# A change to a kernel

A Trainium2 kernel in raw Bass. Each change is traced through the code before it is run; then its result is given, and at the end why.

## The inputs

The reference program's inputs, by name, type and shape:

~~~text
x: float32 [2, 256, 512]
ctx_4096: float32 [2, 512, 512]
mask_1x1xSxS2_ff0: float32 [1, 1, 256, 512]
L0_xattn_x1_scale: float32 [1]
L0_xattn_x1_zp: float32 [1]
L0_xattn_x2_scale: float32 [1]
L0_xattn_x2_zp: float32 [1]
L0_ffn_w1: int32 [5504, 64]
L0_ffn_s1: float32 [11008]
L0_ffn_w2: int32 [5504, 64]
L0_ffn_s2: float32 [11008]
L0_ffn_w3: int32 [5504, 64]
L0_ffn_s3: float32 [11008]
L1_xattn_q_proj_w: float32 [4096, 512]
L1_xattn_k_proj_w: float32 [1024, 512]
L1_xattn_v_proj_w: float32 [1024, 512]
L1_xattn_o_proj_w: float32 [512, 4096]
L1_xattn_q_norm_w: float32 [128]
L1_xattn_k_norm_w: float32 [128]
L1_ffn_gate_w: float32 [8, 512]
L1_ffn_gate_b: float32 [8]
L1_ffn_expert_w: float32 [8, 512, 512]
L1_ffn_expert_b: float32 [8, 512]
~~~

## The kernel

This version passes the check below. Parts that the changes do not touch are left out, as marked.

~~~python
# ... lines 1 to 3 stand in the diff
ALU = mybir.AluOpType
ACT = mybir.ActivationFunctionType
AX = mybir.AxisListType
F32 = mybir.dt.float32
F16 = mybir.dt.float16
BF16 = mybir.dt.bfloat16
I32 = mybir.dt.int32
P = 128
B, S, S2, D = 2, 256, 512, 512
T = B * S // P
C = D // P
KT = S2 // P
HEADS, KV, HD = 32, 8, 128
REP = HEADS // KV
G = KV * B
QT = S // P
GROUP = 64
HIDDEN = 1376
HT = -(-HIDDEN // P)
EXPERTS = 8
EPS = 1e-5
Q_BANKS = [0, 1, 4, 5]
STEPS = EXPERTS + T - 1
SC_IOTA, SC_BEFORE, SC_PLACE, SC_TILE8, SC_N, SC_N8 = 0, 512, 640, 644, 648, 648 + STEPS
SC_COLS = SC_N8 + STEPS
CROSS_BANKS = [6, 7, 2, 3]
V_BANKS = [[0, 1, 4, 5], [0, 1, 2, 3]]
TURN_BANKS = {1: [6, 7, 4, 5], 2: [4, 5, 6, 7], 3: [4, 5, 6, 7]}
START_PIECES = [[], [], [(2, [0, 1, 2, 3])], [], [(3, [0, 1])], [(3, [2])], [(3, [3])], []]
# ... lines 33 to 38 stand in the diff
MID = 128.0
BIG = 3.0e38
WV, WQ, WO = 4, 6, 14
ITEMS = 30
ITEM = 2048
FFN_INT, FFN_SC = 1024, 1536
def kernel_program(nc, x_in, stream, nat_in, ffn_int, ffn_scale, mask_in, small_in, shift_in, ident_in, bias_in, sort_in, out):
    with ExitStack() as ctx:
        def sem(name):
            return ctx.enter_context(nc.semaphore(name))
        arena = ctx.enter_context(nc.sbuf_tensor("arena", [P, 204 * 256], F32))
        def at(kib, n, dtype):
            words = n if dtype in (F32, I32) else n // 2
            a = arena[:, kib * 256:kib * 256 + words]
            return a if dtype == F32 else a.bitcast(dtype)
        x_res = at(0, T * D, F32).rearrange("p (t d) -> p t d", t=T)
        xn = at(8, T * D, F32).rearrange("p (t d) -> p t d", t=T)
# ... lines 56 to 82 left out
        q1 = at(192, T * D, BF16).rearrange("p (t n) -> p t n", t=T)
# ... lines 84 to 94 left out
        q_all = at(124, 2 * G * REP * S, F16)
# ... lines 96 to 104 left out
        sort_c = at(120, SC_COLS, F32)
        xs_hi = at(124, C * 512, F16).rearrange("p (c n) -> p c n", c=C)
        xs_lo = at(128, C * 512, F16).rearrange("p (c n) -> p c n", c=C)
        ys = at(132, T * D, F32)
        ys_hi = at(140, T * D, F16).rearrange("p (t d) -> p t d", t=T)
        ys_lo = at(144, T * D, F16).rearrange("p (t d) -> p t d", t=T)
        perm = at(188, T * 512, F16).rearrange("p (t n) -> p t n", t=T)
        permT = at(192, T * 512, F16).rearrange("p (t n) -> p t n", t=T)
        ident_h = at(196, P, F16)
        before = at(197, P, BF16)
        oneT = at(198, T * P, F16)[0:EXPERTS, :].rearrange("e (t n) -> e t n", t=T)
        bias_f = at(200, D, F32)[0:EXPERTS, :]
        bias_hl = [at(202, D, F16)[0:EXPERTS, :], at(203, D, F16)[0:EXPERTS, :]]
# ... lines 118 to 124 stand in the diff
        eps = sb("eps", [P, 1], F32)
        eps_q = sb("eps_q", [P, 1], F32)
        cst = sb("cst", [P, 12], F32)
        gate_hi = sb("gate_hi", [P, C * EXPERTS], F16)
        gate_lo = sb("gate_lo", [P, C * EXPERTS], F16)
        ln_st = sb("ln_st", [P, T, 6], F32)
        ln_mv = sb("ln_mv", [P, T, 2], F32)
        ln_sd = sb("ln_sd", [P, T], F32)
        ln_r = sb("ln_r", [P, T], F32)
        row_sum = sb("row_sum", [P, T], F32)
        row_term = sb("row_term", [P, T], F32)
        table = sb("table", [P, 2], F32)
        sumsq = sb("sumsq", [P, 2, REP], F32)
# ... lines 138 to 150 stand in the diff
        starts = at(151, EXPERTS + 1, F32)
        passed = at(152, EXPERTS - 1, F32)
        step_e = at(153, STEPS, F32)
        step_key = at(154, STEPS, F32)
        tile_key = at(155, T, F32)
        step_mask = at(156, STEPS, F32)
        step_e_int = at(157, STEPS, I32)
        compare = at(158, STEPS * EXPERTS, F32)
        bank = [ctx.enter_context(nc.psum_tensor(f"bank{i}", [P, 512], F32)) for i in range(8)]
        const_in = sem("const_in")
        eps_set = sem("eps_set")
        x_loaded = sem("x_loaded")
        start_in = [sem(f"start_in{c}") for c in range(C)]
# ... lines 164 to 210 left out
        w13_cut_hi = sem("w13_cut_hi")
        w13_cut_lo = sem("w13_cut_lo")
        w2_cut_hi = sem("w2_cut_hi")
        w2_cut_lo = sem("w2_cut_lo")
        ab_done = sem("ab_done")
        silu_a = sem("silu_a")
        h_ready = sem("h_ready")
        h_cut_hi = sem("h_cut_hi")
        h_cut_lo = sem("h_cut_lo")
        ffn_tile = sem("ffn_tile")
        ffn_out = sem("ffn_out")
        scored = sem("scored")
# ... lines 223 to 229 stand in the diff
        pv_done = sem("pv_done")
        o_hi = sem("o_hi")
        o_lo = sem("o_lo")
        o_group = sem("o_group")
        o_out = sem("o_out")
        logits = sem("logits")
        chosen = sem("chosen")
        choice_turned = sem("choice_turned")
        choice_T = sem("choice_T")
        sort_loaded = sem("sort_loaded")
        xn_hi_cut = sem("xn_hi_cut")
        xn_lo_cut = sem("xn_lo_cut")
# ... lines 242 to 257 left out
        def wait(eng, s, count):
            if not (isinstance(count, int) and count <= 0):
                eng.wait_ge(s, count)
        def chunks(a):
            return a.rearrange("p (c n) -> p c n", c=C)
        def q_part(g, lo, at_, n):
            return q_all[:, bass.ds(g * (2 * REP * S) + lo * (REP * S) + at_, n)]
# ... lines 265 to 271 left out
        def _(sp):
            def load_item(r, slot):
                sp.wait_ge(cut_lo, 2 * C if isinstance(r, int) and r < 4 else C * (r - 1))
                sp.dma_start(ring[:, slot, :], stream[r]).then_inc(ring_in[slot], 16)
            def load_ffn(j, par):
                wait(sp, w2_scaled, j - 1)
# ... lines 278 to 285 left out
            sp.dma_start(ident[:], ident_in).then_inc(const_in, 16)
# ... lines 287 to 295 left out
            with sp.Fori(1, HT // 2) as m:
# ... lines 297 to 308 left out
            def q_group(kv, par):
                if not (isinstance(kv, int) and kv == KV - 1):
# ... lines 311 to 315 left out
            with sp.Fori(1, 3) as m:
# ... lines 317 to 320 left out
            def turn_p(g, par, u):
                if u % 4 == 0:
                    wait(sp, pv_done, 2 * g + u // 4 - 3)
# ... lines 324 to 327 left out
            for g in range(G):
                for u in range(8):
                    turn_p(g, g % 2, u)
            for u in range(4):
                sp.wait_ge(p_landed[u], 16 * G)
            load_item(WO + 1, 1)
            sp.wait_ge(pv_done, 2 * G - 3)
            load_item(WO + 2, 0)
            sp.wait_ge(masked, 8 * G)
            sp.wait_ge(pv_done, 2 * G)
# ... lines 338 to 340 left out
            with sp.Fori(9, ITEMS // 2) as m:
# ... lines 342 to 348 left out
        def _(pool):
# ... lines 350 to 356 left out
            for t in range(T):
                then(nc.gpsimd.tensor_scalar(xn[:, t, :], x_res[:, t, :], ln_mv[:, t, 0:1], ln_r[:, t:t + 1],
                                             ALU.subtract, ALU.mult))
                nc.gpsimd.tensor_scalar(xn[:, t, :], xn[:, t, :], cst[:, 0:1], small[:, 1:2],
                                        ALU.mult, ALU.add).then_inc(x_scaled, 1)
            for b in range(B):
                pool.wait_ge(nat_loaded[b], 16)
                raw = nat[:, b, :]
                then(nc.gpsimd.tensor_scalar(raw, raw, cst[:, 1:2], small[:, 3:4], ALU.mult, ALU.add))
# ... lines 366 to 377 left out
            with pool.Fori(1, HT // 2) as m:
# ... lines 379 to 385 left out
            def q_lo_part(kv, t):
                m = 4 * kv + t
                pool.wait_ge(q_cut_hi, m + 1)
                nc.gpsimd.tensor_tensor(q_nat[t][:, D:2 * D], xn[:, t % 2, :], q_nat[t][:, 0:D],
                                        ALU.subtract).then_inc(q_cut_lo, 1)
            with pool.Fori(0, KV) as kv:
                for t in range(T):
                    q_lo_part(kv, t)
            def p_lo_part(k, u):
                pool.wait_ge(p_hi, k + 1)
                nc.gpsimd.tensor_tensor(p_nat[u][:, S2:2 * S2], xn[:, (u + 2) % 4, :], p_nat[u][:, 0:S2],
                                        ALU.subtract).then_inc(p_lo, 1)
            with pool.Fori(0, G) as g:
# ... lines 399 to 402 left out
            for t in range(T):
                pool.wait_ge(xn_hi_cut, t + 1)
                nc.gpsimd.tensor_tensor(xn_lo[:, t, :], xn[:, t, :], xn_hi[:, t, :], ALU.subtract).then_inc(
                    xn_lo_cut, 1)
        @block.scalar
        def _(act):
            def cut(r, par, target, scale, pieces=range(C)):
                for p in pieces:
                    if p == 0:
                        act.wait_ge(ring_in[par], 8 * (r - par))
                    nc.scalar.activation(target[:, p, :], chunks(ring[:, par, :])[:, p, :], ACT.Copy,
                                         scale=scale).then_inc(cut_hi, 1)
            def layer_norm_std(stage, t0, t1):
                act.wait_ge(ln_stats, T * stage + t1)
                nc.scalar.activation(ln_sd[:, t0:t1], ln_mv[:, t0:t1, 1], ACT.Sqrt, bias=eps[:]).then_inc(ln_std, 1)
            def turned_x(stage, tiles=range(T)):
                for t in tiles:
                    act.wait_ge(xT_turned, T * (stage - 1) + t + 1)
                    nc.scalar.activation(xT_hi[:, :, t * P:(t + 1) * P],
                                         bank[TURN_BANKS[stage][t]][:].rearrange("p (c n) -> p c n", c=C),
                                         ACT.Copy).then_inc(xT_cut_hi, 1)
            def norm_square(n, par, square, source, bias=eps, scale=1.0 / HD):
                act.wait_ge(n_proj, n + 1)
                wait(act, n_inv, n - 1)
                for h in range(REP):
                    nc.scalar.activation(square[:, h * HD:(h + 1) * HD], source[:, h * HD:(h + 1) * HD],
                                         ACT.Square, scale=1.0 / W_SCALE,
                                         accum_out=sumsq[:, par, h:h + 1]).then_inc(n_square, 1)
                act.wait_ge(n_square, REP * (n + 1))
                nc.scalar.activation(rms[:, par, :], sumsq[:, par, :], ACT.Sqrt, bias=bias[:],
                                     scale=scale).then_inc(n_rms, 1)
            def norm_hi(n, par, target, weight):
                act.wait_ge(n_turned, n + 1)
                nc.scalar.activation(target, bank[2 + par][:].rearrange("p (h n) -> p h n", h=REP), ACT.Copy,
                                     scale=weight).then_inc(n_hi, 1)
            def first_cut(p):
                act.wait_ge(start_in[p], 32)
                for r in range(2):
                    nc.scalar.activation(cut_target(r)[0][:, p, :], chunks(ring[:, r, :])[:, p, :], ACT.Copy,
                                         scale=[1.0, W_SCALE][r]).then_inc(cut_hi, 1)
# ... lines 443 to 448 left out
            def k_step(half, i, par):
                norm_square(8 * half + i, par, k_square[:, par, :], bank[par])
                if not (isinstance(i, int) and i < 2):
# ... lines 452 to 454 left out
            def v_cut_piece(i):
                piece = bass.ds(i * 512, 512)
                nc.scalar.activation(wv_flat[0][:, piece], ring_flat[:, piece], ACT.Copy,
                                     scale=W_SCALE).then_inc(cut_hi, 1)
# ... lines 459 to 471 left out
            with act.Fori(1, 4) as m:
# ... lines 473 to 478 left out
            nc.scalar.activation(gate_hi[:], small[:, 24:56], ACT.Copy, scale=W_SCALE).then_inc(cst_ready, 1)
            def v_step(half, i, par):
# ... lines 481 to 483 left out
                nc.scalar.activation(v_hi[:, REP * half:REP * half + REP, bass.ds(i * P, P)],
                                     bank[V_BANKS[half][par]][:].rearrange("p (h n) -> p h n", h=REP), ACT.Copy,
                                     scale=1.0 / W_SCALE).then_inc(v_cut_hi, 1)
# ... lines 487 to 491 left out
            def w13_floats(j, par):
                act.wait_ge(w13_nibbles, j + 1)
                wait(act, w13_cut_lo, j - 1)
                nc.scalar.activation(w13_f[par], nib[:, 0:1024], ACT.Copy).then_inc(w13_float, 1)
            def w2_floats(j, par):
                act.wait_ge(w2_nibbles, j + 1)
                wait(act, w2_cut_lo, j - 1)
                nc.scalar.activation(w2_f[par], nib[:, 1024:1536], ACT.Copy).then_inc(w2_float, 1)
            def w13_hi_part(j, par):
                act.wait_ge(w13_scaled, j + 1)
                wait(act, ab_done, j - 1)
                nc.scalar.activation(w13_hi[par], w13_f[par], ACT.Copy, scale=W_SCALE).then_inc(w13_cut_hi, 1)
            def w2_hi_part(j, par):
                act.wait_ge(w2_scaled, j + 1)
                wait(act, ffn_tile, j - 1)
                nc.scalar.activation(w2_hi[par], w2_f[par], ACT.Copy, scale=W_SCALE).then_inc(w2_cut_hi, 1)
            def weights_in(j, par):
                if not (isinstance(j, int) and not 0 <= j + 2 < HT):
                    w2_floats(j + 2, par)
                if not (isinstance(j, int) and j + 3 >= HT):
                    w13_floats(j + 3, 1 - par)
            def weights_cut(j, par):
                if not (isinstance(j, int) and not 0 <= j + 2 < HT):
                    w13_hi_part(j + 2, par)
                if not (isinstance(j, int) and not 0 <= j + 1 < HT):
# ... lines 517 to 527 left out
            def q_cut(kv, par, pieces=range(C)):
                if 0 in pieces and not (isinstance(kv, int) and kv < 2):
                    act.wait_ge(n_proj, 16 + 4 * kv - 4)
                cut(WQ + kv, par, chunks(wq_hi[par]), W_SCALE, pieces)
            def ffn_step(j, par):
                weights_in(j, par)
                act.wait_ge(ab_done, j + 1)
                wait(act, h_ready, j - 1)
                nc.scalar.activation(xn[:, par, :], bank[2 * par][:], ACT.Silu, scale=1.0 / W_SCALE).then_inc(silu_a, 1)
                act.wait_ge(h_ready, j + 1)
                wait(act, ffn_tile, j - 1)
                nc.scalar.activation(h_hi[par], xn[:, 2 + par, :], ACT.Copy).then_inc(h_cut_hi, 1)
# ... lines 540 to 542 left out
            with act.Fori(1, 4) as m:
# ... lines 544 to 551 left out
            def o_cut(kv, par, pieces=range(C)):
                wait(act, o_group, kv - 1)
                first = isinstance(kv, int) and kv < 2
                cut(WO + kv if first else 2 * kv + 13, par if first else 1, chunks(wo_hi[par]), W_SCALE, pieces)
            def q_group(kv, par):
                for t in range(T):
                    if isinstance(kv, int) and kv + 1 >= KV:
                        o_cut(0, 0, Q_PIECES[t])
                    elif not (isinstance(kv, int) and kv == 0):
                        q_cut(kv + 1, 1 - par, Q_PIECES[t])
                    if not (isinstance(kv, int) and kv == 0 and t < 2):
                        q_square_of(kv, t)
            for t in range(T):
                layer_norm_std(2, t, t + 1)
                if t == T - 1:
                    for n in range(2):
                        q_square_of(0, n)
                turned_x(2, [t])
            q_group(0, 0)
            q_group(1, 1)
            with act.Fori(1, 3) as m:
                q_group(2 * m, 0)
                q_group(2 * m + 1, 1)
            q_group(6, 0)
# ... lines 576 to 586 stand in the diff
                        act.wait_ge(cut_lo, C * WO)
# ... lines 588 to 604 stand in the diff
            with act.Fori(2, G) as g:
                for u in range(8):
                    attend(g, u)
            p_hi_part(G - 1, 7)
# ... lines 609 to 618 stand in the diff
            with act.Fori(1, KV // 2) as m:
                e_cut(2 * m - 2, 4 * m + 12, 0)
                o_cut(2 * m, 0)
                e_cut(2 * m - 1, 4 * m + 14, 0)
                o_cut(2 * m + 1, 1)
            e_cut(EXPERTS - 2, ITEMS - 2, 0)
            e_cut(EXPERTS - 1, ITEMS - 1, 1)
            def xn_hi_part(t):
                act.wait_ge(xn_ready, 2 * T + t + 1)
                nc.scalar.activation(xn_hi[:, t, :], xn[:, t, :], ACT.Copy).then_inc(xn_hi_cut, 1)
            layer_norm_std(3, 0, 1)
            layer_norm_std(3, 1, 2)
            for t in range(T):
# ... lines 632 to 639 left out
            for c in range(C):
                act.wait_ge(sort_hi, c + 1)
                nc.scalar.activation(xs_hi[:, c, :], bank[4 + c][:], ACT.Copy).then_inc(xs_hi_ready, 1)
            for t in range(T):
                act.wait_ge(perm_turned, t + 1)
                nc.scalar.activation(permT[:, t, :], bank[4 + t][:].bitcast(F16)[:, 0:512], ACT.Copy).then_inc(
                    permT_ready, 1)
            for t in range(T):
                act.wait_ge(e_added, EXPERTS + t)
                nc.scalar.activation(ys_hi[:, t, :], ys[:, t * D:(t + 1) * D], ACT.Copy).then_inc(ys_hi_cut, 1)
        @block.vector
        def _(dve):
# ... lines 652 to 656 left out
            def cut(c, par, hi, lo, scale, pieces=range(C)):
                for p in pieces:
                    dve.wait_ge(cut_hi, C * c + p + 1)
                    nc.vector.scalar_tensor_tensor(lo[:, p, :], chunks(ring[:, par, :])[:, p, :], scale,
# ... lines 661 to 664 left out
            def layer_norm_out(stage, t):
                dve.wait_ge(ln_std, 1 + T * (stage - 1) + t + 1)
                then(nc.vector.reciprocal(ln_r[:, t:t + 1], ln_sd[:, t:t + 1]))
                nc.vector.tensor_scalar(xn[:, t, :], x_res[:, t, :], ln_mv[:, t, 0:1], ln_r[:, t:t + 1],
# ... lines 669 to 675 left out
            def norm_scale(n, par, unit, source):
                dve.wait_ge(n_rms, n + 1)
                nc.vector.reciprocal(inv_rms[:, par, :], rms[:, par, :]).then_inc(n_inv, 1)
                dve.wait_ge(n_inv, n + 1)
                if unit is k_unit:
                    wait(dve, n_turned, n - 1)
                else:
                    wait(dve, q_cut_lo, n - 17)
                nc.vector.scalar_tensor_tensor(
                    unit[:, par, :].rearrange("p (h n) -> p h n", h=REP),
                    source[:].rearrange("p (h n) -> p h n", h=REP), 1.0 / W_SCALE,
                    inv_rms[:, par, :].unsqueeze(2).broadcast_to([P, REP, HD]), ALU.mult,
# ... lines 688 to 705 left out
            def k_step(half, i, par):
                norm_scale(8 * half + i, par, k_unit, bank[par])
                if not (isinstance(i, int) and i < 2):
# ... lines 709 to 716 left out
            def quantise_tokens(t):
                dve.wait_ge(x_scaled, t + 1)
                then(nc.vector.tensor_scalar(xn[:, t, :], xn[:, t, :], 255.0, 0.0, ALU.min, ALU.max))
                then(nc.vector.tensor_scalar(q1[:, t, :], xn[:, t, :], ROUND, ROUND + MID, ALU.add,
                                             ALU.subtract))
                nc.vector.tensor_reduce(row_sum[:, t:t + 1], q1[:, t, :], AX.X, ALU.add).then_inc(q1_ready, 1)
            def quantise_context(b):
                dve.wait_ge(nat_scaled, b + 1)
                nc.vector.tensor_scalar(q2[:, b, :, :], chunks(nat[:, b, :]), ROUND, ROUND + MID,
                                        ALU.add, ALU.subtract).then_inc(q2_ready, 1)
            def turned_q1(t):
                dve.wait_ge(q1_turned, t + 1)
                nc.vector.tensor_copy(q1T[:, :, t * P:(t + 1) * P],
                                      bank[6 + t % 2][:].bitcast(BF16)[:, 0:KT * P].rearrange(
# ... lines 731 to 737 stand in the diff
                nc.vector.tensor_scalar(cst[:, 3:4], small[:, 1:2], -1.0, MID, ALU.mult, ALU.add)
                then(nc.vector.tensor_scalar(cst[:, 4:5], small[:, 3:4], -1.0, MID, ALU.mult, ALU.add))
                then(nc.vector.tensor_tensor(cst[:, 5:6], cst[:, 3:4], cst[:, 4:5], ALU.mult))
                then(nc.vector.tensor_scalar(cst[:, 5:6], cst[:, 5:6], float(S2), None, ALU.mult))
                then(nc.vector.tensor_scalar(cst[:, 10:11], small[:, 4:5], float(HD) ** -0.25, None, ALU.mult))
                nc.vector.tensor_tensor(cst[:, 11:12], cst[:, 10:11], small[:, 5:6], ALU.mult).then_inc(cst_ready, 1)
                dve.wait_ge(x_loaded, 16)
                layer_norm_stats(0)
            def first_rstd():
                dve.wait_ge(ln_std, 1)
                then(nc.vector.reciprocal(ln_r[:], ln_sd[:]))
                then(nc.vector.tensor_tensor(first[:], ln_r[:], ln_r[:], ALU.mult))
                then(nc.vector.scalar_tensor_tensor(first[:], ln_mv[:, :, 1], eps[:], first[:], ALU.add, ALU.mult))
                then(nc.vector.tensor_scalar(first[:], first[:], -0.5, 1.5, ALU.mult, ALU.add))
                nc.vector.tensor_tensor(ln_r[:], ln_r[:], first[:], ALU.mult).then_inc(ln_rstd, 1)
# ... lines 753 to 771 left out
            with dve.Fori(1, 3) as m:
# ... lines 773 to 793 left out
            then(nc.vector.tensor_scalar(row_term[:], row_sum[:], cst[:, 4:5], cst[:, 5:6], ALU.mult, ALU.add))
# ... lines 795 to 797 left out
            for t in range(T + 1):
                if t < T:
                    dve.wait_ge(cross_done, t + 1)
                    ins = nc.vector.scalar_tensor_tensor(cross[:, t % 2, :], bank[CROSS_BANKS[t]][:],
                                                         row_term[:, t:t + 1], col_term[:, t // QT, :],
                                                         ALU.add, ALU.add)
                    ins.then_inc(cross_used, 1)
                    dve.wait_ge(cross_used, t + 1)
                    then(nc.vector.scalar_tensor_tensor(x_res[:, t, :], cross[:, t % 2, :], cst[:, 2:3],
                                                        x_res[:, t, :], ALU.mult, ALU.add))
# ... lines 808 to 811 left out
            def unpack_w13(j, par):
                dve.wait_ge(ffn_in[par], 16 * (j + 2 - par))
                wait(dve, w13_float, j)
# ... lines 815 to 820 left out
            def unpack_w2(j, par):
                wait(dve, w2_float, j)
# ... lines 823 to 836 left out
            def weights_in(j, par):
                if not (isinstance(j, int) and not 0 <= j + 2 < HT):
                    unpack_w2(j + 2, par)
                if not (isinstance(j, int) and j + 3 >= HT):
                    unpack_w13(j + 3, 1 - par)
            def weights_cut(j, par):
                if not (isinstance(j, int) and not 0 <= j + 2 < HT):
                    w13_lo_part(j + 2, par)
                if not (isinstance(j, int) and not 0 <= j + 1 < HT):
# ... lines 846 to 858 left out
            def ffn_step(j, par):
                weights_in(j, par)
                dve.wait_ge(silu_a, j + 1)
                wait(dve, h_cut_lo, j - 1)
                nc.vector.scalar_tensor_tensor(xn[:, 2 + par, :], xn[:, par, :], 1.0 / W_SCALE,
                                               bank[2 * par + 1][:], ALU.mult, ALU.mult).then_inc(h_ready, 1)
                dve.wait_ge(h_cut_hi, j + 1)
                nc.vector.tensor_tensor(h_lo[par], xn[:, 2 + par, :], h_hi[par], ALU.subtract).then_inc(h_cut_lo, 1)
# ... lines 867 to 869 left out
            with dve.Fori(1, 4) as m:
# ... lines 871 to 876 left out
            def q_norm(kv, t):
                m = 4 * kv + t
                norm_scale(16 + m, t % 2, xn[:, 0:2, :], bank[Q_BANKS[t]])
                dve.wait_ge(n_unit, 16 + m + 1)
                wait(dve, q_landed[t], 16 * kv)
                nc.vector.tensor_scalar(q_nat[t][:, 0:D], xn[:, t % 2, :], 1.0, None, ALU.mult).then_inc(q_cut_hi, 1)
            def residual(stage, done, banks, scale):
                lag = 1 if stage == 2 else 2
                for t in range(T + lag):
                    if t < T:
                        dve.wait_ge(done, t + 1)
                        then(nc.vector.scalar_tensor_tensor(x_res[:, t, :], banks[t][:], scale, x_res[:, t, :],
                                                            ALU.mult, ALU.add))
# ... lines 890 to 898 left out
            def o_cut(kv, par, pieces=range(C)):
                first = isinstance(kv, int) and kv < 2
                cut(WO + kv if first else 2 * kv + 13, par if first else 1, chunks(wo_hi[par]),
                    chunks(wo_lo[par]), W_SCALE, pieces)
            def q_group(kv, par):
                for t in range(T):
                    if isinstance(kv, int) and kv + 1 >= KV:
                        o_cut(0, 0, Q_PIECES[t])
                    elif not (isinstance(kv, int) and kv == 0):
                        q_cut(kv + 1, 1 - par, Q_PIECES[t])
                    if not (isinstance(kv, int) and kv == 0 and t < 2):
                        q_norm(kv, t)
            q_group(0, 0)
            q_group(1, 1)
            with dve.Fori(1, 3) as m:
                q_group(2 * m, 0)
# ... lines 915 to 962 stand in the diff
            dve.wait_ge(pv_done, 2 * G)
            with dve.Fori(1, KV // 2) as m:
                e_cut(2 * m - 2, 4 * m + 12, 0)
                o_cut(2 * m, 0)
                e_cut(2 * m - 1, 4 * m + 14, 0)
                o_cut(2 * m + 1, 1)
            e_cut(EXPERTS - 2, ITEMS - 2, 0)
            e_cut(EXPERTS - 1, ITEMS - 1, 1)
            dve.wait_ge(cst_ready, 2)
            then(nc.vector.scalar_tensor_tensor(gate_lo[:], small[:, 24:56], W_SCALE, gate_hi[:], ALU.mult,
                                                ALU.subtract))
            dve.wait_ge(bias_loaded, 16)
# ... lines 975 to 978 left out
            nc.vector.tensor_copy(ident_h, ident[:])
            residual(3, o_out, bank[0:4], 1.0 / (W_SCALE * O_SCALE))
            def over(a, shape):
                return a.broadcast_to(shape)
# ... lines 983 to 986 left out
            then(nc.vector.scalar_tensor_tensor(lg[:], bank[0][:, 0:T * EXPERTS].rearrange("p (t e) -> p t e", t=T),
                                                1.0 / W_SCALE, over(gate_bias.unsqueeze(1), te), ALU.mult, ALU.add))
            then(nc.vector.tensor_reduce(top[:], lg[:], AX.X, ALU.max))
            then(nc.vector.tensor_tensor(cand[:], lg[:], over(top[:].unsqueeze(2), te), ALU.is_lt))
            then(nc.vector.scalar_tensor_tensor(cand[:], cand[:], float(EXPERTS), over(index.unsqueeze(1), te),
                                                ALU.mult, ALU.add))
            then(nc.vector.tensor_reduce(first[:], cand[:], AX.X, ALU.min))
            chosen_of = over(first[:].unsqueeze(2), te)
            then(nc.vector.tensor_tensor(onehot[:], over(index.unsqueeze(1), te), chosen_of, ALU.is_equal))
            nc.vector.tensor_copy(choice_b, onehot[:])
            nc.vector.tensor_tensor(below, over(iota[:, 0:EXPERTS + 1].unsqueeze(1), [P, T, EXPERTS + 1]),
                                    over(first[:].unsqueeze(2), [P, T, EXPERTS + 1]), ALU.is_gt).then_inc(chosen, 1)
            dve.wait_ge(counted, 1)
            counts = bank[1][:, 0:T * EXPERTS].rearrange("p (t e) -> p t e", t=T)
            then(nc.vector.tensor_tensor(cand[:], onehot[:], counts, ALU.mult))
            nc.vector.tensor_copy(starts, bank[1][:, T * EXPERTS:T * EXPERTS + EXPERTS + 1])
            then(nc.vector.tensor_reduce(place, cand[:], AX.X, ALU.add))
# ... lines 1004 to 1014 left out
            then(nc.vector.tensor_reduce(passed, c73, AX.X, ALU.add))
            then(nc.vector.tensor_tensor(passed, passed, index[:, 0:EXPERTS - 1], ALU.add))
# ... lines 1017 to 1020 left out
            then(nc.vector.tensor_reduce(step_e, ce, AX.X, ALU.add))
            nc.vector.tensor_copy(step_e_int, step_e).then_inc(steps_ready, 1)
            then(nc.vector.scalar_tensor_tensor(step_key, step_e, -7.0, sort_c[:, SC_N8:SC_N8 + STEPS],
                                                ALU.mult, ALU.add))
# ... lines 1025 to 1028 left out
            then(nc.vector.tensor_reduce(tile_key, ct, AX.X, ALU.add))
            then(nc.vector.tensor_tensor(tile_key, tile_key, sort_c[:, SC_TILE8:SC_TILE8 + T], ALU.add))
# ... lines 1031 to 1034 left out
            then(nc.vector.tensor_reduce(step_mask, cm, AX.X, ALU.add))
# ... lines 1036 to 1045 left out
            for n in range(STEPS):
# ... lines 1047 to 1050 left out
                wait(dve, e_added, n)
                nc.vector.scalar_tensor_tensor(rows, bank[n % 4][:], step_mask[:, n:n + 1], rows, ALU.mult,
                                               ALU.add).then_inc(e_added, 1)
# ... lines 1054 to 1056 left out
            for t in range(T):
                dve.wait_ge(moe_out, t + 1)
                nc.vector.tensor_tensor(x_res[:, t, :], bank[4 + t][:], x_res[:, t, :], ALU.add).then_inc(result, 1)
        @block.tensor
        def _(pe):
            def three(out_ap, pairs, start=True, stop=True):
                n = 0
                for (w_hi, w_lo), (m_hi, m_lo) in pairs:
                    for w, m in ((w_hi, m_hi), (w_hi, m_lo), (w_lo, m_hi)):
                        mm = nc.tensor.matmul(out_ap, w, m, start=start and n == 0,
                                              stop=stop and n == 3 * len(pairs) - 1, skip_group_check=True)
                        n += 1
                return mm
            def turn_x(stage, tiles=range(T)):
                for t in tiles:
                    pe.wait_ge(xn_ready, T * (stage - 1) + t + 1)
                    for c in range(C):
                        mm = nc.tensor.transpose(bank[TURN_BANKS[stage][t]][:, c * P:(c + 1) * P], xn[:, t, c * P:(c + 1) * P],
                                                 ident[:])
                    mm.then_inc(xT_turned, 1)
            def norm_turn(n, par, unit):
                pe.wait_ge(n_unit, n + 1)
                wait(pe, n_lo, n - 1)
                for h in range(REP):
                    mm = nc.tensor.transpose(bank[2 + par][:, h * HD:(h + 1) * HD],
                                             unit[:, par, h * HD:(h + 1) * HD], ident[:])
                mm.then_inc(n_turned, 1)
# ... lines 1084 to 1088 left out
            def k_step(half, i, par):
                n = 8 * half + i
                wait(pe, n_unit, n - 1)
                if isinstance(n, int) and n == 0:
                    for c in range(C):
                        pe.wait_ge(cut_lo, 2 * (c + 1))
                        mm = three(bank[0][:], [((cT_hi[:, c, 0:P], cT_lo[:, c, 0:P]),
# ... lines 1096 to 1098 left out
                    mm.then_inc(n_proj, 1)
                else:
                    kv_project(i, par, half, wk_hi, wk_lo).then_inc(n_proj, 1)
                if not (isinstance(n, int) and n < 2):
# ... lines 1103 to 1108 left out
            with pe.Fori(2, 4) as m:
                for u in range(2):
                    k_step(0, 2 * m + u, u)
            pe.wait_ge(cut_lo, C * 4)
            with pe.Fori(0, 4) as m:
                for u in range(2):
                    k_step(1, 2 * m + u, u)
            norm_turn(14, 0, k_unit)
            def v_step(half, i, par):
                n = 8 * half + i
                wait(pe, v_cut_lo, n - 3)
                kv_project(i, V_BANKS[half][par], half, wv_hi, wv_lo).then_inc(v_proj, 1)
            def turn_q1(t):
                pe.wait_ge(q1_ready, t + 1)
# ... lines 1123 to 1129 stand in the diff
                for c in range(KT):
                    mm = nc.tensor.matmul(bank[4 + b][:], ones_b[:], q2[:, b, c, :], start=(c == 0),
                                          stop=(c == KT - 1))
                mm.then_inc(col_sum, 1)
            turn_q1(0)
            turn_q1(1)
            pe.wait_ge(cut_lo, C * (WV + 1))
            v_step(0, 0, 0)
            norm_turn(15, 1, k_unit)
            sum_columns(0)
            sum_columns(1)
            turn_q1(2)
            turn_q1(3)
# ... lines 1143 to 1145 left out
            for t in range(T):
                for c in range(KT):
                    mm = nc.tensor.matmul(bank[CROSS_BANKS[t]][:], q1T[:, c, t * P:(t + 1) * P], q2[:, t // QT, c, :],
                                          start=(c == 0), stop=(c == KT - 1))
                mm.then_inc(cross_done, 1)
# ... lines 1151 to 1160 left out
            with pe.Fori(0, 2) as m:
                for u in range(4):
                    v_step(1, 4 * m + u, u)
            def ffn_ab(j, par):
                pe.wait_ge(w13_cut_lo, j + 1)
                wait(pe, h_ready, j - 1)
                for mat in range(2):
                    mm = three(bank[2 * par + mat][:],
# ... lines 1169 to 1171 left out
                mm.then_inc(ab_done, 1)
            def ffn_down(j, par, start=False, stop=False):
                pe.wait_ge(h_cut_lo, j + 1)
                pe.wait_ge(w2_cut_lo, j + 1)
                for t in range(T):
                    tok = slice(t * P, (t + 1) * P)
                    mm = three(bank[4 + t][:], [((h_hi[par][:, tok], h_lo[par][:, tok]), (w2_hi[par], w2_lo[par]))],
                               start=start, stop=stop)
                    if stop:
                        mm.then_inc(ffn_out, 1)
                if not stop:
                    mm.then_inc(ffn_tile, 1)
# ... lines 1184 to 1189 left out
            with pe.Fori(1, HT // 2) as m:
# ... lines 1191 to 1197 left out
            def token_unit(where, t, w_hi, w_lo, stage=None):
                tok = slice(t * P, (t + 1) * P)
                for c in range(C):
                    if c == C // 2 and stage and t + 1 < T:
                        turn_x(stage, [t + 1])
                    mm = three(where[:], [((xT_hi[:, c, tok], xT_lo[:, c, tok]),
                                           (w_hi[:, c * 512:(c + 1) * 512], w_lo[:, c * 512:(c + 1) * 512]))],
                               start=(c == 0), stop=(c == C - 1))
                return mm
            def q_group(kv, par):
                pe.wait_ge(cut_lo, C * (WQ + kv + 1))
                for t in range(T):
                    n = 16 + 4 * kv + t
                    start = isinstance(kv, int) and kv == 0
                    if start:
                        pe.wait_ge(xT_cut_lo, T + t + 1)
                    wait(pe, n_unit, n - 3)
# ... lines 1215 to 1218 left out
            with pe.Fori(1, KV // 2) as m:
                q_group(2 * m, 0)
                q_group(2 * m + 1, 1)
            def score(g, u):
                wait(pe, masked, 8 * g + u - 3)
                at_ = u // 2 * S + u % 2 * P
                three(bank[u % 4][:], [((q_part(g, 0, at_, P), q_part(g, 1, at_, P)),
                                        (kT_flat[0][:, bass.ds(g * S2, S2)],
                                         kT_flat[1][:, bass.ds(g * S2, S2)]))]).then_inc(scored, 1)
            def values(g, par, pair, c):
                turned = pT[2 * par + pair]
                if c == 0:
                    for u in range(4 * pair, 4 * pair + 4):
                        pe.wait_ge(p_landed[u], 16 * (g + 1))
                    wait(pe, o_lo, 2 * g + pair - 1)
                off = g * S2 + c * P
                mm = three(bank[6 + pair][:], [((v_flat[0][:, bass.ds(off, P)], v_flat[1][:, bass.ds(off, P)]),
                                                (turned[:, c, :], turned[:, KT + c, :]))],
# ... lines 1237 to 1244 stand in the diff
                    values(g - 2, par, 1, u)
            for t in range(T):
                pe.wait_ge(q_landed[t], 16)
            for u in range(8):
                if u < 4:
                    pe.wait_ge(n_unit, 16 + T * KV - 3 + u)
                attend(0, 0, u)
            for u in range(8):
                attend(1, 1, u)
            for t in range(T):
                pe.wait_ge(q_landed[t], 16 * KV)
            with pe.Fori(1, G // 2) as m:
                for par in range(2):
# ... lines 1258 to 1263 stand in the diff
                pe.wait_ge(o_lo, 4 * kv + 4)
                pe.wait_ge(cut_lo, C * (WO + 1 if isinstance(kv, int) and kv == 0 else 2 * kv + 14))
                for t in range(T):
                    pairs = []
                    for h in range(REP):
                        g, at_ = 2 * kv + t // QT, h * S + (t % QT) * P
                        pairs.append(((q_part(g, 0, at_, P), q_part(g, 1, at_, P)),
                                      (wo_hi[par][:, h * D:(h + 1) * D], wo_lo[par][:, h * D:(h + 1) * D])))
                    if stop and t == T - 1:
                        turn_x(3, [0])
                        three(bank[t][:], pairs[:2], start=start, stop=False)
                        turn_x(3, [1])
                        mm = three(bank[t][:], pairs[2:], start=False, stop=True)
                    else:
                        mm = three(bank[t][:], pairs, start=start, stop=stop)
                    if stop:
                        mm.then_inc(o_out, 1)
                if not stop:
                    mm.then_inc(o_group, 1)
            pe.wait_ge(masked, 8 * G)
            o_step(0, 0, start=True)
            o_step(1, 1)
            with pe.Fori(1, KV // 2 - 1) as m:
# ... lines 1287 to 1306 left out
            for t in range(T):
                mm = nc.tensor.matmul(bank[1][:, T * EXPERTS:T * EXPERTS + EXPERTS + 1], ones_b[:], below[:, t, :],
                                      start=(t == 0), stop=(t == T - 1), skip_group_check=True)
            mm.then_inc(counted, 1)
            for t in range(T):
                mm = nc.tensor.transpose(bank[2][0:EXPERTS, t * P:(t + 1) * P], onehot[:, t, :], ident[:])
            mm.then_inc(choice_turned, 1)
            for part, done, where in ((xn_hi, sort_hi, 4), (xn_lo, sort_lo, 0)):
                for c in range(C):
# ... lines 1316 to 1318 left out
                    for t in range(T):
# ... lines 1320 to 1322 left out
                        mm = nc.tensor.matmul(bank[where + c][:], part[:, t, c * P:(c + 1) * P], perm[:, t, :],
                                              start=(t == 0), stop=(t == T - 1))
                    mm.then_inc(done, 1)
            for t in range(T):
                pe.wait_ge(xs_hi_ready, t + 1)
                for i in range(T):
                    mm = nc.tensor.transpose(bank[4 + t][:].bitcast(F16)[:, i * P:(i + 1) * P],
                                             perm[:, t, i * P:(i + 1) * P], ident_h)
                mm.then_inc(perm_turned, 1)
# ... lines 1332 to 1334 left out
            for n in range(STEPS):
                e = nc.values_load(step_e_int[0:1, n:n + 1], engines=(mybir.EngineType.PE,),
                                   min_val=max(0, n - T + 1), max_val=min(EXPERTS - 1, n))
                wait(pe, e_added, n - 3)
# ... lines 1339 to 1347 left out
            for i in range(T):
                pe.wait_ge(ys_lo_cut, i + 1)
                for t in range(T):
                    for part in (ys_hi, ys_lo):
                        last = i == T - 1 and part is ys_lo
                        mm = nc.tensor.matmul(bank[4 + t][:], permT[:, t, i * P:(i + 1) * P], part[:, i, :],
                                              start=False, stop=last, skip_group_check=True)
                    if last:
                        mm.then_inc(moe_out, 1)
def hidden_tiles(a):
    import numpy as np
    pad = np.zeros((HT * P - a.shape[0],) + a.shape[1:], a.dtype)
    return np.concatenate([a, pad]).reshape((HT, P) + a.shape[1:])
def kernel(**inputs):
    import numpy as np
    import concourse.bacc as bacc
    from concourse import mybir as mb
    from concourse.bass_utils import run_bass_kernel_spmd as run
# ... lines 1366 to 1412 left out
    arrays = {"x": x.reshape(B * S, D)[:, order], "stream": np.stack(stream),
              "nat": np.stack([item(c[order][:, order]) for c in context]), "ffn_int": ffn_int, "ffn_scale": ffn_scale,
              "mask": a["mask_1x1xSxS2_ff0"].reshape(S, S2), "small": small, "shift": shift,
              "ident": np.eye(P, dtype=np.float32), "bias": a["L1_ffn_expert_b"][:, order],
# ... lines 1417 to 1425 left out
~~~

## The check

Each version is built for the chip and then run in the instruction-level simulator with its race detector on. The run must end, and the outputs must be finite and agree with the reference within bounds. A version can fail by a data race, a semaphore race, a deadlock, NaN or inf, wrong values, a read of memory that it has not written, or a refusal by the build. The simulator fills memory that was never written with NaN and refuses most reads of bytes that still belong to an earlier tile.

## Change 1, to the kernel above

~~~diff
--- before.py
+++ after.py
@@ -1,3 +1,4 @@
+import math
 from contextlib import ExitStack
 import concourse.bass as bass
 from concourse import mybir
@@ -33,6 +34,7 @@
 Q_PIECES = [[0, 1], [2], [3], []]
 W_SCALE = 64.0
 P_SCALE = 1024.0
+P_LIFT = math.log(P_SCALE)
 O_SCALE = 16.0
 Q_SCALE = float(HD) ** 0.5
 ROUND = 12582912.0
@@ -118,7 +120,7 @@
         def sb(name, shape, dtype):
             return ctx.enter_context(nc.sbuf_tensor(name, shape, dtype))
         ident = sb("ident", [P, P], F32)
-        ident_b = sb("ident_b", [P, P], BF16)
+        ident_b = at(16, P, BF16)
         ones_b = sb("ones_b", [P, P], BF16)
         small = sb("small", [P, 56], F32)
         shift = sb("shift", [P, 6], I32)
@@ -138,13 +140,13 @@
         rms = sb("rms", [P, 2, REP], F32)
         inv_rms = sb("inv_rms", [P, 2, REP], F32)
         nmax = sb("nmax", [P, 4], F32)
-        psum_p = sb("psum_p", [P, 4], F32)
-        inv_p = sb("inv_p", [P, 4], F32)
-        lg = sb("lg", [P, T, EXPERTS], F32)
+        lift = sb("lift", [P, 4], F32)
+        psum_p = sb("psum_p", [P, 8], F32)
+        inv_p = sb("inv_p", [P, 8], F32)
+        inv_row = sb("inv_row", [P, 512], F32)
         top = sb("top", [P, T], F32)
-        cand = sb("cand", [P, T, EXPERTS], F32)
         first = sb("first", [P, T], F32)
-        onehot = sb("onehot", [P, T, EXPERTS], F32)
+        lg, cand, onehot = [at(160 + i, T * EXPERTS, F32).rearrange("p (t e) -> p t e", t=T) for i in range(3)]
         choice_b = at(148, T * EXPERTS, BF16).rearrange("p (t e) -> p t e", t=T)
         below = at(149, T * (EXPERTS + 1), BF16).rearrange("p (t e) -> p t e", t=T)
         place = at(150, T, F32)
@@ -223,7 +225,10 @@
         masked = sem("masked")
         exped = sem("exped")
         inverted = sem("inverted")
-        p_ready = sem("p_ready")
+        lifted = sem("lifted")
+        spread = sem("spread")
+        spread_out = sem("spread_out")
+        o_scaled = sem("o_scaled")
         p_landed = [sem(f"p_landed{u}") for u in range(8)]
         p_hi = sem("p_hi")
         p_lo = sem("p_lo")
@@ -576,11 +581,11 @@
             q_group(7, 1)
             nc.scalar.activation(table[:, 1:2], eps[:], ACT.Exp)
             def o_hi_part(g, pair):
-                act.wait_ge(pv_done, 2 * g + pair + 1)
+                act.wait_ge(o_scaled, 2 * g + pair + 1)
                 nc.scalar.activation(q_part(g, 0, pair * 512, 512), bank[6 + pair][:], ACT.Copy,
-                                     scale=O_SCALE / P_SCALE).then_inc(o_hi, 1)
+                                     scale=O_SCALE).then_inc(o_hi, 1)
             def p_hi_part(g, u):
-                act.wait_ge(p_ready, 8 * g + u + 1)
+                act.wait_ge(exped, 8 * g + u + 1)
                 wait(act, p_landed[u], 16 * g)
                 if isinstance(g, int) and g == 0:
                     if u < 4:
@@ -588,17 +593,23 @@
                     else:
                         act.wait_ge(q_landed[u - 4], 16 * KV)
                 nc.scalar.activation(p_nat[u][:, 0:S2], xn[:, (u + 2) % 4, :], ACT.Copy).then_inc(p_hi, 1)
+            def spread_copy(g, pair):
+                act.wait_ge(spread, 2 * g + pair + 1)
+                wait(act, o_scaled, 2 * g + pair)
+                nc.scalar.activation(inv_row[:], bank[4 + pair][:], ACT.Copy).then_inc(spread_out, 1)
             def attend(g, u):
                 k = 8 * g + u
-                act.wait_ge(masked, k + 1)
-                nc.scalar.activation(xn[:, (u + 2) % 4, :], xn[:, (u + 2) % 4, :], ACT.Exp, bias=nmax[:, u % 4:u % 4 + 1],
-                                     scale=-1.0, accum_out=psum_p[:, u % 4:u % 4 + 1]).then_inc(exped, 1)
                 if u:
                     p_hi_part(g, u - 1)
                 elif not (isinstance(g, int) and g == 0):
                     p_hi_part(g - 1, 7)
-                if u % 4 == 0 and not (isinstance(g, int) and g < 2):
+                act.wait_ge(lifted, k + 1)
+                nc.scalar.activation(xn[:, (u + 2) % 4, :], xn[:, (u + 2) % 4, :], ACT.Exp, bias=lift[:, u % 4:u % 4 + 1],
+                                     scale=-1.0, accum_out=psum_p[:, u:u + 1]).then_inc(exped, 1)
+                if u % 4 == 1 and not (isinstance(g, int) and g < 2):
                     o_hi_part(g - 2, u // 4)
+                if u % 4 == 3 and not (isinstance(g, int) and g == 0):
+                    spread_copy(g - 1, u // 4)
             for g in range(2):
                 for u in range(8):
                     attend(g, u)
@@ -609,10 +620,10 @@
             o_hi_part(G - 2, 0)
             o_hi_part(G - 2, 1)
             o_hi_part(G - 1, 0)
+            o_hi_part(G - 1, 1)
             for u in range(4, 8):
                 act.wait_ge(p_landed[u], 16 * G)
             o_cut(1, 1)
-            o_hi_part(G - 1, 1)
             def e_cut(j, r, slot):
                 cut(r, slot, chunks(we_hi[:, bass.ds(j * ITEM, ITEM)]), W_SCALE)
             act.wait_ge(scored, 8 * G)
@@ -731,7 +742,7 @@
                                           "p (k n) -> p k n", k=KT)).then_inc(q1T_ready, 1)
             def constants_and_stats():
                 dve.wait_ge(const_in, 48)
-                nc.vector.tensor_copy(ident_b[:], ident[:])
+                nc.vector.tensor_copy(ident_b, ident[:])
                 then(nc.vector.reciprocal(cst[:, 0:1], small[:, 0:1]))
                 nc.vector.reciprocal(cst[:, 1:2], small[:, 2:3])
                 nc.vector.tensor_tensor(cst[:, 2:3], small[:, 0:1], small[:, 2:3], ALU.mult)
@@ -915,48 +926,59 @@
                 q_group(2 * m + 1, 1)
             q_group(6, 0)
             q_group(7, 1)
+            def o_scale(g, pair):
+                dve.wait_ge(pv_done, 2 * g + pair + 1)
+                dve.wait_ge(spread_out, 2 * g + pair + 1)
+                nc.vector.tensor_tensor(bank[6 + pair][:], bank[6 + pair][:], inv_row[:],
+                                        ALU.mult).then_inc(o_scaled, 1)
             def o_lo_part(g, pair):
                 dve.wait_ge(o_hi, 2 * g + pair + 1)
                 nc.vector.scalar_tensor_tensor(q_part(g, 1, pair * 512, 512), bank[6 + pair][:],
-                                               O_SCALE / P_SCALE, q_part(g, 0, pair * 512, 512), ALU.mult,
+                                               O_SCALE, q_part(g, 0, pair * 512, 512), ALU.mult,
                                                ALU.subtract).then_inc(o_lo, 1)
-            def invert(k, v):
-                dve.wait_ge(exped, k + 1)
-                nc.vector.reciprocal(inv_p[:, v % 4:v % 4 + 1], psum_p[:, v % 4:v % 4 + 1]).then_inc(inverted, 1)
-            def normalise(k, v):
-                dve.wait_ge(inverted, k + 1)
-                nc.vector.tensor_scalar(xn[:, (v + 2) % 4, :], xn[:, (v + 2) % 4, :], inv_p[:, v % 4:v % 4 + 1],
-                                        P_SCALE, ALU.mult, ALU.mult).then_inc(p_ready, 1)
+            def invert(g, pair):
+                dve.wait_ge(exped, 8 * g + 4 * pair + 4)
+                wait(dve, spread, 2 * g + pair - 1)
+                nc.vector.reciprocal(inv_p[:, 4 * pair:4 * pair + 4], psum_p[:, 4 * pair:4 * pair + 4]).then_inc(
+                    inverted, 1)
             def attend(g, u):
                 k = 8 * g + u
                 first = isinstance(g, int) and g == 0
+                if u % 4 == 0 and not (isinstance(g, int) and g < 2):
+                    o_scale(g - 2, u // 4)
+                if u % 4 == 2 and not (isinstance(g, int) and g < 2):
+                    o_lo_part(g - 2, u // 4)
+                if u == 5:
+                    invert(g, 0)
+                if u == 1 and not first:
+                    invert(g - 1, 1)
                 dve.wait_ge(scored, k + 1)
                 wait(dve, p_lo, k - 3)
                 if first and u == 0:
                     dve.wait_ge(mask_loaded, 16)
                 if first and u in (2, 3):
                     dve.wait_ge(q_cut_lo, T * KV - 3 + u)
-                if not (first and u == 0):
-                    invert(k - 1, u + 7)
                 nc.vector.tensor_tensor_reduce(xn[:, (u + 2) % 4, :], bank[u % 4][:], mask[:, u % 2, :], -1.0, BIG,
                                                ALU.add, ALU.min, nmax[:, u % 4:u % 4 + 1]).then_inc(masked, 1)
-                if not (first and u == 0):
-                    normalise(k - 1, u + 7)
-                if u % 4 == 1 and not (isinstance(g, int) and g < 2):
-                    o_lo_part(g - 2, u // 4)
+                dve.wait_ge(masked, k + 1)
+                nc.vector.tensor_scalar(lift[:, u % 4:u % 4 + 1], nmax[:, u % 4:u % 4 + 1], P_LIFT, None,
+                                        ALU.add).then_inc(lifted, 1)
             for g in range(2):
                 for u in range(8):
                     attend(g, u)
             with dve.Fori(2, G) as g:
                 for u in range(8):
                     attend(g, u)
-            invert(8 * G - 1, 7)
-            normalise(8 * G - 1, 7)
+            o_scale(G - 2, 0)
+            invert(G - 1, 1)
             o_lo_part(G - 2, 0)
+            o_scale(G - 2, 1)
             o_lo_part(G - 2, 1)
+            o_scale(G - 1, 0)
             o_lo_part(G - 1, 0)
+            o_scale(G - 1, 1)
+            o_lo_part(G - 1, 1)
             o_cut(1, 1)
-            o_lo_part(G - 1, 1)
             def e_cut(j, r, slot):
                 cut(r, slot, chunks(we_hi[:, bass.ds(j * ITEM, ITEM)]), chunks(we_lo[:, bass.ds(j * ITEM, ITEM)]),
                     W_SCALE)
@@ -1123,7 +1145,7 @@
                 wait(pe, q1T_ready, t - 1)
                 for c in range(KT):
                     mm = nc.tensor.transpose(bank[6 + t % 2][:].bitcast(BF16)[:, c * P:(c + 1) * P],
-                                             q1[:, t, c * P:(c + 1) * P], ident_b[:])
+                                             q1[:, t, c * P:(c + 1) * P], ident_b)
                 mm.then_inc(q1_turned, 1)
             def sum_columns(b):
                 pe.wait_ge(q2_ready, b + 1)
@@ -1237,8 +1259,20 @@
                            start=(c == 0), stop=(c == KT - 1))
                 if c == KT - 1:
                     mm.then_inc(pv_done, 1)
+            def spread_sums(g, pair):
+                pe.wait_ge(inverted, 2 * g + pair + 1)
+                wait(pe, spread_out, 2 * g + pair - 1)
+                for j in range(4):
+                    u = 4 * pair + j
+                    mm = nc.tensor.transpose(bank[4 + pair][:, j * P:(j + 1) * P],
+                                             inv_p[:, u:u + 1].broadcast_to([P, P]), ident[:])
+                mm.then_inc(spread, 1)
             def attend(g, par, u):
                 score(g, u)
+                if u == 2 and not (isinstance(g, int) and g == 0):
+                    spread_sums(g - 1, 0)
+                if u == 6 and not (isinstance(g, int) and g == 0):
+                    spread_sums(g - 1, 1)
                 if u >= 4 and not (isinstance(g, int) and g == 0):
                     values(g - 1, 1 - par, 0, u - 4)
                 if u < 4 and not (isinstance(g, int) and g < 2):
@@ -1258,6 +1292,8 @@
                     for u in range(8):
                         attend(2 * m + par, par, u)
             for g, pair in ((G - 2, 1), (G - 1, 0), (G - 1, 1)):
+                if g == G - 1:
+                    spread_sums(g, pair)
                 for c in range(KT):
                     values(g, g % 2, pair, c)
             def o_step(kv, par, start=False, stop=False):
~~~

### Trace

1. Hunks in order.
 - `import math` and `P_LIFT = math.log(P_SCALE)`.
 - `ident_b` becomes `at(16, P, BF16)`.
 - `lift` and `inv_row` are added, `psum_p` and `inv_p` widen to 8 columns, and `lg`, `cand`, `onehot` move to KiB 160 to 162.
 - Semaphores: `p_ready` goes; `lifted`, `spread`, `spread_out`, `o_scaled` come.
 - ScalarE: `o_hi_part` waits on `o_scaled`, `p_hi_part` on `exped`; new `spread_copy` (bank 4+pair to `inv_row`); `attend` is reordered.
 - ScalarE tail: `o_hi_part(G - 1, 1)` moves before `o_cut(1, 1)`.
 - VectorE: the `ident_b` copy loses its index; `o_scale` is new; `invert` works on four columns; `normalise` is removed; `lift` is computed; the tail is rewritten.
 - TensorE: the `ident_b` operand; `spread_sums` into banks 4 and 5, called in `attend` and in the tail.

2. Does SBUF still hold it? The arena is 204 KiB. The Trainium skill's SBUF page gives about 208 KiB usable, leaving 4096 bytes.
 - Before, the `sb` tensors come to 2216 bytes. Removed: 256 + 3·128 = 640. Added: `lift` 16, `psum_p` 16, `inv_p` 16, `inv_row` 2048.
 - The new sum is 3672 bytes. Rounding each tensor to 32 bytes adds 232, giving 3904, below 4096. It fits under that rounding.

3. Do the moved tensors overwrite live bytes?
 - `q_all` starts at KiB 124 and holds 2·16·1024 fp16 = 64 KiB, so KiB 160 to 162 lie inside it. `lg` is first written after `residual(3, o_out, ...)`, which waits for `o_out` of all four tiles, hence after TensorE's last `q_part` reads. That closes.
 - KiB 16 starts just after `xn` (8 to 16). The other names that may lie there are in left-out lines; nothing printed collides. The `ident_b` copy still precedes the `q1` transposes.

4. Are the new operands legal?
 - `o_scale` reads one PSUM tensor and one SBUF tensor and writes fp32 PSUM, which VectorE may do.
 - The transpose reads `inv_p[:, u:u + 1]` broadcast to [128, 128] and writes 128 fp32 columns. Four of them fill one 2 KiB bank. Each output row i, column q holds `inv_p[q, u]`; score u covers tokens 128·u, so column j·128 for u = 4·pair + j matches the order in bank 6+pair.

5. Is a score slot or its statistic overwritten early?
 - VectorE's write of `xn` slot k waits `wait(dve, p_lo, k - 3)`, so item k-4 has been through `p_hi` and `p_lo`. The same wait protects `nmax` and `lift`.
 - `lift` reads `nmax` after `dve.wait_ge(masked, k + 1)`, so the same-engine read has its semaphore.
 - `psum_p` column 0 of group g+1 is written after `lifted` 8(g+1)+1, behind `invert(g, 0)` at VectorE's `attend(g, 5)`; `invert(g, 1)` at `attend(g+1, 1)` precedes `lifted` for u = 4. These hold.

6. Do banks 4 and 5 conflict with the Q projections? TensorE waits `n_unit` up to 16 + 32 in `attend(0, 0, 3)`, so the norms have read them before the first `spread_sums(0, 0)` in `attend(1, 1, 2)`. Reuse waits on `spread_out` 2g+pair-1. No conflict.

7. First trip, g = 1.
 - VectorE's `invert(0, 0)` at `attend(0, 5)` waits `exped` 4 and raises `inverted` to 1. TensorE spreads at u = 2, `spread` 1.
 - ScalarE's `spread_copy(0, 0)` at u = 3 waits `o_scaled` 0, a no-op, then `spread_out` is 1.
 - TensorE spreads pair 1 at u = 6, and values of group 0 pair 0 end at u = 7 with `pv_done` 1.
 - ScalarE's `spread_copy(0, 1)` at u = 7 waits `o_scaled` 1, from `o_scale(0, 0)` at VectorE's `attend(2, 0)`. Does VectorE get there? `attend(1, 7)` needs `p_lo` 12, which needs the `p_hi` of item 11, issued in ScalarE's `attend(1, 4)`. Yes; no cycle.

8. Middle trip, g = 8.
 - ScalarE's `spread_copy(7, 0)` at u = 3 waits `o_scaled` 14, from `o_scale(6, 1)` at VectorE's `attend(8, 4)`. That needs `pv_done` 14, set by TensorE at u = 3, and `spread_out` 14, from `spread_copy(6, 1)` in ScalarE's `attend(7, 7)`. Both come earlier.
 - `inv_row` is rewritten only after the prior `o_scaled`. `o_hi_part(6, 0)` at u = 1 waits `o_scaled` 13, from VectorE's `attend(8, 0)`. The steady state moves.

9. Last trip and tail, G = 16. Which instruction copies the spread sums of group 15?
 - The only caller is `if u % 4 == 3 and not (isinstance(g, int) and g == 0): spread_copy(g - 1, u // 4)`. For g from 1 to 15 it covers groups 0 to 14, two each: 30 increments of `spread_out`.
 - After the loop ScalarE issues `p_hi_part(G - 1, 7)`, then directly `o_hi_part(G - 2, 0)`, `o_hi_part(G - 2, 1)`, `o_hi_part(G - 1, 0)`, `o_hi_part(G - 1, 1)`. The kernel's listing leaves out no line here, so no unseen line holds another call.
 - TensorE does have the tail spreads: `if g == G - 1: spread_sums(g, pair)`. `spread_sums(15, 0)` waits `inverted` 31 and `spread_out` 29; `spread_sums(15, 1)` waits `inverted` 32 and `spread_out` 30. Both are met, so `spread` reaches 32 with banks 4 and 5 filled.
 - VectorE's tail runs `o_scale(14, 0)` (`spread_out` 29), `invert(15, 1)`, `o_lo_part(14, 0)`, `o_scale(14, 1)` (`spread_out` 30), `o_lo_part(14, 1)`. Then `o_scale(15, 0)` executes `dve.wait_ge(spread_out, 2 * g + pair + 1)` with 31.

10. Can anything raise `spread_out` to 31? The semaphore is new, and its sole increment is in `spread_copy`. ScalarE's queue meanwhile stands in `o_hi_part(15, 0)` at `act.wait_ge(o_scaled, 31)`, whose increment is the blocked `o_scale(15, 0)`. ScalarE waits for VectorE, and VectorE for a copy that ScalarE never issues. TensorE then stops in `o_step(0, 0)` at `pe.wait_ge(o_lo, 4 * kv + 4)` or a later one of that form, since `o_lo` ends at 30 of 32.

11. Weighing. The space sum is close but fits, and the slot, bank and `inv_row` orders hold through the loop. The missing copies for group 15 are certain on every schedule, because 30 increments cannot meet a wait for 31. The forecast is a hang at the end of attention, before any output is written.

Verdict before the run: it deadlocks (chance of passing: 2 in 100).

### Result

The version deadlocked.

~~~text
DeadlockException: Deadlock detected!
simulate(): machine quiescent with 49 timeline(s) still parked — deadlock:
  core 0 I-1703: parked on SemWait { wait: SyncWait { sync_type: semaphore, id: 178, ant_name: Some("o_scaled"), wait_mode: sem_ge_imm, wait_value: Some(31), wait_reg: None }, receive_overhead_ns: 8 }
  core 0 I-3038: parked on SemWait { wait: SyncWait { sync_type: semaphore, id: 177, ant_name: Some("spread_out"), wait_mode: sem_ge_imm, wait_value: Some(31), wait_reg: None }, receive_overhead_ns: 7 }
  core 0 I-5805: parked on SemWait { wait: SyncWait { sync_type: semaphore, id: 120, ant_name: Some("cut_lo"), wait_mode: sem_ge_imm, wait_value: Some(64), wait_reg: None }, receive_overhead_ns: 29 }
[cut]
~~~

## Trying a fix

Steps 9 and 10 found this fault: I-3038 is parked on `spread_out` 31 and I-1703 on `o_scaled` 31. The repair has to supply both group 15 copies on ScalarE, each before the `o_hi_part` that depends on it. The printed message is cut after `cut_lo` 64.

~~~diff
--- before.py
+++ after.py
@@ -620,5 +620,7 @@
             o_hi_part(G - 2, 0)
             o_hi_part(G - 2, 1)
+            spread_copy(G - 1, 0)
             o_hi_part(G - 1, 0)
+            spread_copy(G - 1, 1)
             o_hi_part(G - 1, 1)
             for u in range(4, 8):
~~~

The first copy waits for `spread` 31 and `o_scaled` 30, which `o_scale(14, 1)` supplies; the second waits for 32 and 31. They raise `spread_out` to 31 and 32, so both last scalings run and no cycle remains. No space is added. The risk is a fault behind the hang: `ident_b` at KiB 16 or the tensors at KiB 160 may collide with names in left-out lines, or the cuts may race. A pass is likely. Chance of passing: 83 in 100.

The patched version passed the check.

The pass confirms that the two added calls end the hang: the loop's 30 copies and these 2 make 32. It also bears out the forecast that nothing hidden behind the hang fails the check, though it tests no hunk of the change alone, and the patched version was not run on a chip. The patch is a cure, adds only the missing copies and gives up no part of the change.

## Why change 1 failed

The deciding rule comes from the code's own counts: a wait for 31 cannot be met by 30 increments, whatever the schedule. Before the change `o_hi_part` waited only for `pv_done`, and VectorE's tail made its own last calls, `invert(8 * G - 1, 7)` and `normalise(8 * G - 1, 7)`. A chip would hang too (not run): the Trainium skill's page on debugging hangs lists unsatisfiable semaphore waits as a cause.

The trace in hindsight. Step 9 decided it by counting the increments of `spread_out`; step 10 closed it with the waits that depend on each other.

Step 10 is false in "TensorE then stops in `o_step(0, 0)` at `pe.wait_ge(o_lo, 4 * kv + 4)` or a later one of that form". `o_lo` reaches 30, so the waits for 4 and 8 are met. `cut_lo` is at 60, which lets kv = 0 through; kv = 1 needs 4·16 = 64 and stops there.

The waits at 31 settle that the loop does not stall, the doubt of steps 7 and 8. Step 3 on KiB 16 and step 6 on the projections rest partly on left-out lines; the pass of the patched version shows no fault there.

To carry over. When a pipelined stage called with `g - 1` is added to a loop, count its increments through the last group and check that each engine's tail, not just the producer's and consumer's, makes the remaining calls.
